# A change to a kernel

A Trainium2 kernel in Tile for eight cores. Each change is traced through the code before it is run; then its result is given, and at the end why.

## The inputs

From the reference program:

~~~python
kernel_name = 'mk_vit_tower_d1_tok_img256_r4_9e0397'
~~~

The reference program's inputs, by name, type and shape, before any split over the cores:

~~~text
x: bfloat16 [64, 128, 64, 3]
L0_tok_ln0_g: bfloat16 [192]
L0_tok_ln0_b: bfloat16 [192]
L0_tok_ln1_g: bfloat16 [128]
L0_tok_ln1_b: bfloat16 [128]
L0_tok_conv1_w: bfloat16 [128, 128, 5, 3]
L0_tok_conv1_b: bfloat16 [128]
L0_tok_conv2_w: bfloat16 [128, 128, 5, 2]
L0_tok_conv2_b: bfloat16 [128]
L0_tok_conv3_w: bfloat16 [256, 128, 5, 2]
L0_tok_conv3_b: bfloat16 [256]
L0_tok_out_w: bfloat16 [128, 64]
L0_tok_out_b: bfloat16 [64]
L0_attn_wqv_w: bfloat16 [1536, 64]
L0_attn_wqv_b: bfloat16 [1536]
L0_attn_wk: bfloat16 [8, 64]
L0_attn_fanin_w: bfloat16 [64, 64]
L0_attn_fanin_b: bfloat16 [64]
L0_ffn_router_w: bfloat16 [32, 64]
L0_ffn_router_b: bfloat16 [32]
L0_ffn_W1: bfloat16 [32, 64, 16]
L0_ffn_b1: bfloat16 [32, 16]
L0_ffn_W2: bfloat16 [32, 16, 64]
L0_ffn_b2: bfloat16 [32, 64]
~~~

## The kernel

This version passes the check below. Parts that the changes do not touch are left out, as marked.

~~~python
from contextlib import ExitStack
from concourse import mybir
import concourse.bass as bass
A = mybir.AluOpType
F = mybir.ActivationFunctionType
ET_ = mybir.EngineType
BF = mybir.dt.bfloat16
F32 = mybir.dt.float32
U32 = mybir.dt.uint32
NB = 8
NH = 8
EPS = 1e-5
TINY = 1e-12
BIG = 1e30
PARTS = [[0, 1, 2, 3, 4, 5, 6], [7]]
DMA_T = (0, 1, 2, 3, 4, 5)
COLD = 27000
FAST = 2
POOL_Z = 2
WARM = 7
URGENT = 0.9
POOL_LAST = 46
WIN = 16
GROUPS = [[0], [1], [2, 3], [4, 5], [6, 7]]
def input_shard_spec():
    return {"x": (("core_a", "core_b", "hbm"), None, None, None)}
class Op:
    __slots__ = ("engs", "cost", "fn", "deps", "prio", "acq", "rel", "lat", "eng", "start", "end", "slot", "seq", "users", "left", "res", "flex")
class Sched:
    def __init__(self):
        self.ops = []
        self.wr = {}
        self.rd = {}
        self.readers = {}
        self.prio = 0
        self.slots = {}
    def pool(self, name, n):
        self.slots[name] = n
    def add(self, eng, cost, fn, r=(), w=(), acq=None, rel=None, lat=200, prio=None, at=None, res=0, flex=False):
        o = Op()
        o.engs = eng if isinstance(eng, dict) else {eng: cost}
        o.cost, o.fn, o.acq, o.rel, o.lat = cost, fn, acq, rel or (), lat
        o.prio = self.prio if prio is None else prio
        o.eng = o.start = o.end = o.slot = None
        o.seq = len(self.ops)
        o.res = res
        o.flex = flex
        deps = set()
        for k in r:
            deps.update(self.wr.get(k, ()))
        for k in w:
            deps.update(self.wr.get(k, ()))
            deps.update(self.rd.get(k, ()))
        for tl in o.rel:
            for d in self.readers.setdefault(tl, []):
                if self.ops[d].engs.keys() != o.engs.keys():
                    deps.add(d)
            self.readers[tl].append(o.seq)
        if at is not None:
            o.start = at
        o.deps = deps
        for k in w:
            self.wr[k] = [o.seq]
            self.rd[k] = []
        for k in r:
            self.rd.setdefault(k, []).append(o.seq)
        self.ops.append(o)
        return o
    def join(self, key, keys):
        self.wr[key] = [d for k in keys for d in self.wr[k]]
        self.rd.setdefault(key, [])
    def run(self):
        ops = self.ops
# ... lines 74 to 82 left out
        def release_op(o):
            t = 0.0
            for d in o.deps:
                p = ops[d]
                same = p.eng in o.engs and len(o.engs) == 1
                t = max(t, p.end + (p.lat if not same else (0 if p.eng == "P" else 120)))
            rt[o.seq] = t
            for e in o.engs:
                ready[e].append(o)
# ... lines 92 to 113 left out
        while n_todo:
# ... lines 115 to 168 left out
            for tl in o.rel:
                tiles_left[tl] -= 1
                tl.last = max(getattr(tl, "last", 0.0), o.end + o.lat)
                if tiles_left[tl] == 0:
                    pk, i = holder[tl]
                    held[pk][i] = False
                    free_at[pk][i] = tl.last
            for u in o.users:
                u.left -= 1
                if u.left == 0:
                    release_op(u)
            n_todo -= 1
            done.append(o)
        done.sort(key=lambda o: (o.start, o.seq))
        return done
def c_act(n, psum=False, ptr=0):
    return ((61 if psum else 112) + 112 * ptr + n) / 1.2
def c_dve(n, psum=False, ptr=0, acc=1):
    return ((62 if psum else 66) + 58 * ptr + n / acc) / 0.96
def c_pe(n, k=1):
    return max(26.0, n / 1.95 + 2.5) * k
def c_tt(n):
    return 140 + 2.11 * n
class Lazy:
    def __init__(self, pool, shape, dt, name):
        self.pool, self.shape, self.dt, self.name, self.t = pool, shape, dt, name, None
        self.slot = None
    def __call__(self):
        if self.t is None:
            nm = self.name if self.slot is None else f"{self.slot[0]}{self.slot[1]}"
            self.t = self.pool.tile(self.shape, self.dt, name=nm)
        return self.t
def kernel(tc, ins, outs):
    nc = tc.nc
    out = outs[0][:]
    ins = {k: v[:] for k, v in ins.items()}
    V, S_, G, PE = nc.vector, nc.scalar, nc.gpsimd, nc.tensor
    with ExitStack() as st:
        cst = st.enter_context(tc.sbuf_pool(name="cst", bufs=1))
        dpool = st.enter_context(tc.sbuf_pool(name="dpool", bufs=1))
        psw = st.enter_context(tc.psum_pool(name="psw", bufs=1))
        sc = Sched()
        sc.pool("w", 4)
# ... lines 212 to 216 left out
        def sb(shape, dt=F32, name="t"):
            uid[0] += 1
            return cst.tile(shape, dt, name=f"{name}_{uid[0]}")
        ring = {}
        def rsb(shape, dt, name, i):
            if (name, i) not in ring:
                ring[name, i] = sb(shape, dt, name)
            return ring[name, i]
        def ps(shape, dt=F32):
            return Lazy(psw, shape, dt, "w")
        def load(key, at):
            o = sc.add({"L": 0}, 0, None, w=[key], at=at)
            return o
        S_.preload_act_table_set("exp_and_others")
        x_sb = sb([128, NB, 192], BF, "x")
        c1w = sb([128, 128, 15], BF, "c1w")
        c2w = sb([128, 128, 10], BF, "c2w")
        c3w = sb([128, 2, 128, 10], BF, "c3w")
        gb = sb([128, 4, 192], BF, "gb")
        cb = sb([128, 1], BF, "cb")
        cb2 = sb([128, 3], BF, "cb2")
        outw = sb([128, 64], BF, "outw")
        ob_bc = sb([128, 64], BF, "ob_bc")
        gcol = sb([128, 2], BF, "gcol")
        wqe = sb([128, 12, 65], BF, "wqe")
        wkc = sb([128, 4], BF, "wkc")
        wkT = sb([128, 8], BF, "wkT")
        misc = sb([128, 128], BF, "misc")
        WV = sb([65, 1024], BF, "WV")
        WQ = sb([65, NH, 2, 64], BF, "WQ")
        FW = sb([65, 96], BF, "FW")
        W1 = sb([128, 512], BF, "W1")
        W2 = sb([128, 4, 64], BF, "W2")
        B2 = sb([128, 64], BF, "B2")
        xr = ins["x"].rearrange("b t j d -> t b (j d)")
        nc.sync.dma_start(out=x_sb[:, 0:1], in_=xr[:, 0:1])
        nc.scalar.dma_start(out=c1w[:], in_=ins["L0_tok_conv1_w"].rearrange("o i h w -> o i (h w)"))
        def bcast(i, nm):
            src = ins["L0_tok_" + nm]
            nc.sync.dma_start(out=gb[:, i, 0:src.shape[0]], in_=src.partition_broadcast(128))
        bcast(0, "ln0_g")
        bcast(1, "ln0_b")
        nc.sync.dma_start(out=cb[:, 0:1], in_=ins["L0_tok_conv1_b"].unsqueeze(1))
        nc.scalar.dma_start(out=c2w[:], in_=ins["L0_tok_conv2_w"].rearrange("o i h w -> o i (h w)"))
        bcast(2, "ln1_g")
        bcast(3, "ln1_b")
        nc.sync.dma_start(out=cb2[:, 0:1], in_=ins["L0_tok_conv2_b"].unsqueeze(1))
        nc.sync.dma_start(out=cb2[:, 1:3], in_=ins["L0_tok_conv3_b"].rearrange("(a p) -> p a", p=128))
        nc.sync.dma_start(out=x_sb[:, 1:NB], in_=xr[:, 1:NB])
        nc.scalar.dma_start(out=c3w[:], in_=ins["L0_tok_conv3_w"].rearrange("(a o) i h w -> o a i (h w)", o=128))
        nc.sync.dma_start(out=wqe[:, :, 0:64], in_=ins["L0_attn_wqv_w"].rearrange("(c p) d -> p c d", p=128))
        nc.sync.dma_start(out=wqe[:, :, 64], in_=ins["L0_attn_wqv_b"].rearrange("(c p) -> p c", p=128))
        wkf = ins["L0_attn_wk"]
        nc.sync.dma_start(out=wkc[:], in_=wkf.flatten().rearrange("(c p) -> p c", p=128))
        nc.sync.dma_start(out=wkT[0:64], in_=wkf.rearrange("h w -> w h"))
        nc.sync.dma_start(out=wkT[64:128], in_=wkf.rearrange("h w -> w h"))
        nc.sync.dma_start(out=outw[:], in_=ins["L0_tok_out_w"])
        nc.sync.dma_start(out=ob_bc[:], in_=ins["L0_tok_out_b"].partition_broadcast(128))
        nc.sync.dma_start(out=gcol[:, 0:1], in_=ins["L0_tok_ln1_g"].unsqueeze(1))
        nc.sync.dma_start(out=gcol[:, 1:2], in_=ins["L0_tok_ln1_b"].unsqueeze(1))
        G.memset(misc[:], 0.0)
        G.memset(W1[:], 0.0)
        G.memset(B2[:], 0.0)
        nc.sync.dma_start(out=misc[0:64, 0:64], in_=ins["L0_attn_fanin_w"])
        nc.sync.dma_start(out=misc[64:96, 0:64], in_=ins["L0_ffn_router_w"])
        nc.sync.dma_start(out=misc[0:64, 64:65], in_=ins["L0_attn_fanin_b"].unsqueeze(1))
        nc.sync.dma_start(out=misc[64:96, 64:65], in_=ins["L0_ffn_router_b"].unsqueeze(1))
        nc.sync.dma_start(out=W1[0:64, :].rearrange("d (e h) -> d e h", h=16), in_=ins["L0_ffn_W1"].rearrange("e d h -> d e h"))
        nc.sync.dma_start(out=W1[64:65, :], in_=ins["L0_ffn_b1"].flatten().unsqueeze(0))
        nc.sync.dma_start(out=W2[:], in_=ins["L0_ffn_W2"].rearrange("e h d -> (e h) d").rearrange("(c p) d -> p c d", p=128))
        nc.sync.dma_start(out=B2[96:128, :], in_=ins["L0_ffn_b2"])
        for key, at in (("x0", 2400), ("gb0", 5650), ("c1w", 4150), ("cb", 6000), ("c2w", 5750), ("gb1", 6600), ("cb2", 7200), ("x", 9300),
                        ("c3w", 10570), ("wqe", 12500), ("wkc", 12800), ("wkT", 13300), ("outw", 14000), ("misc", 16000), ("ffn", 18000)):
            load(key, at)
        ident = sb([128, 128], BF, "ident")
        rot = sb([128, 128], BF, "rot")
        one4 = sb([65, 4], BF, "one4")
        iota = sb([128, 32], F32, "iota")
        mkt = sb([128, 512], BF, "mkt")
        cbf = sb([128, 4], F32, "cbf")
        gcf = sb([128, 2], F32, "gcf")
        xin1 = [sb([128, len(g), 68, 3], BF, "xin1") for g in GROUPS]
        xin2 = [sb([128, len(g), 68, 3], BF, "xin2") for g in GROUPS]
        xin3 = [sb([128, len(g), 68, 2], BF, "xin3") for g in GROUPS]
        XZ = [sb([128, 192], BF, "XZ") for _ in range(NB)]
        XT1 = [sb([65, 128], BF, "XT1") for _ in range(NB)]
        ZT = [sb([128, 128], BF, "ZT") for _ in range(NB)]
        ZZ = [sb([128, 128], BF, "ZZ") for _ in range(2)]
        X5 = [sb([128, 128], BF, "X5") for _ in range(2)]
        XO = [sb([128, 128], BF, "XO") for _ in range(NB)]
        OH = [sb([128, 128], BF, "OH") for _ in range(NB)]
        VF = [sb([128, NH, 65], BF, "VF") for _ in range(NB)]
        OUT = [sb([128, len(p), 64], BF, "OUT") for p in PARTS]
        EVERY = [sb([128, 8, len(p) * 64], BF, "EVERY") for p in PARTS]
        V.memset(one4[:], 0.0)
        V.memset(one4[64:65], 1.0)
        mhalf = sb([128, 1], F32, "mhalf")
        V.memset(mhalf[:], -0.5)
        G.memset(ident[:], 0.0)
        G.affine_select(out=ident[:], in_=ident[:], compare_op=A.not_equal, fill=1.0, base=0,
                        pattern=[[-1, 128]], channel_multiplier=1)
        load("ident", 1500)
        zero = sb([128, 512], BF, "zero")
        V.memset(zero[:], 0.0)
        load("zero", 700)
        wp = ps([128, 512])
        def warm():
            for _ in range(WARM):
                PE.matmul(wp()[:], zero[:, 0:128], zero[:], start=True, stop=True)
        sc.add("P", WARM * 427 / 1.55, warm, r=["zero"], w=[wp], acq=("w", wp), rel=[wp], prio=-2)
        def pads(g):
            for t in (xin1, xin2, xin3):
                G.memset(t[g][:, :, 0:2], 0.0)
                G.memset(t[g][:, :, 66:68], 0.0)
        pads(0)
        P_SETUP, = (0,)
        sc.prio = P_SETUP
        def setup_pool():
            G.tensor_copy(rot[:, 0:64], ident[:, 64:128])
            G.tensor_copy(rot[:, 64:128], ident[:, 0:64])
            for t in XZ[0:1]:
                G.memset(t[:], 0.0)
            for t in XT1[0:1]:
                G.memset(t[64:65], 1.0)
            for t in VF[0:1]:
                G.memset(t[:, :, 64:65], 1.0)
        sc.add("G", 900, setup_pool, r=["ident"], w=["setup0"])
        def setup(key, ops, prio, r=()):
            ks = []
            for i, (c, f) in enumerate(ops):
                sc.add("G", c, f, r=r, w=[(key, i)], prio=prio)
                ks.append((key, i))
            sc.join(key, ks)
        def ms(t, n, v):
            return (60 + 0.5 * n, lambda: G.memset(t, v))
        ops = []
        for g in range(1, len(GROUPS)):
            ops.append((500, lambda g=g: pads(g)))
        ops += [ms(t[:], 192, 0.0) for t in XZ[1:]]
        ops += [ms(t[64:65], 128, 1.0) for t in XT1[1:] + ZT]
        ops += [ms(t[:, :, 64:65], 8, 1.0) for t in VF[1:]]
        ops += [ms(t[:], 128, 0.0) for t in X5]
        ops += [(300, lambda t=t: (G.memset(t[:], 0.0), G.memset(t[:, 64:65], 1.0))) for t in ZZ]
        setup("setup1", ops, 2.5)
        ops = []
        for t in XO:
            ops += [(400, lambda t=t: (G.memset(t[64:96], 0.0), G.memset(t[64:65], 1.0)))]
        ops += [ms(t[:], 128, 0.0) for t in OH]
        ops.append((100, lambda: G.iota(iota[:], pattern=[[1, 32]], base=0, channel_multiplier=0, allow_small_or_imprecise_dtypes=True)))
        def mask():
            G.affine_select(out=mkt[:].rearrange("q (e h) -> q e h", h=16), in_=mkt[:].rearrange("q (e h) -> q e h", h=16),
                            compare_op=A.is_equal, fill=-BIG, base=-96, pattern=[[-1, 32], [0, 16]], channel_multiplier=1)
        sc.add("G", 250, lambda: G.memset(mkt[:], 0.0), w=["mk0"], prio=15)
        sc.add("G", 650, mask, r=["mk0"], w=["mk1"], prio=15)
        sc.add("G", 700, lambda: G.tensor_copy(W1[96:128, :], mkt[96:128, :]), r=["mk1", "ffn"], w=["mk2"], prio=15)
        setup("setup2", ops, 15, r=["mk2"])
        sc.add("A", 100, lambda: S_.copy(cbf[:, 0:1], cb[:]), r=["cb"], w=["cbf"])
        sc.add("A", 100, lambda: S_.copy(cbf[:, 1:4], cb2[:]), r=["cb2"], w=["cbf2"])
        sc.add("A", 100, lambda: S_.copy(gcf[:], gcol[:]), r=["outw"], w=["gcf"])
        def stats(srcs, key_r, n):
            m = len(srcs)
            mv = sb([128, m, 2], F32, "mv")
            s6 = sb([128, m, 6], F32, "s6")
            lg = sb([128, m], F32, "lg")
            r = sb([128, m], F32, "r")
            uid[0] += 1
            k = ("ln", uid[0])
            for i, s in enumerate(srcs):
                sc.add("V", c_dve(n), lambda i=i, s=s: V.bn_stats(s6[:, i], s), r=key_r, w=[(k, "s", i)], res=1 if i == 0 else 0)
            for i in range(m):
                sc.add("V", 75, lambda i=i: V.bn_aggr(mv[:, i], s6[:, i]), r=[(k, "s", i)], w=[(k, "m", i)])
            sc.add("V", 70, lambda: V.tensor_scalar(lg[:], mv[:, :, 1], EPS, None, op0=A.add), r=[(k, "m", i) for i in range(m)], w=[(k, "l")])
            sc.add("G", 345 + 160 * m, lambda: G.tensor_tensor(r[:], lg[:], mhalf[:].to_broadcast([128, m]), op=A.pow), r=[(k, "l")], w=[(k, "r")], res=-1)
            return mv, r, [(k, "m", i) for i in range(m)] + [(k, "r")]
        lnc = [0]
        def ln_apply(fast, dst, srcs, key_r, mv, r, kst, gi, n, key_w, extra=()):
            m = len(srcs)
            lnc[0] = (lnc[0] + 1) % 6
            tmp = rsb([128, 2, 192], F32, "lnt", lnc[0])[:, 0:m, 0:n]
            kt = ("lnt", lnc[0])
            rr = list(key_r) + kst + [f"gb{gi // 2}"] + list(extra)
            rr0 = [k for k in rr if k not in kst[-1:]]
            if fast:
                for b in range(m):
                    sc.add("V", c_dve(n, ptr=1), lambda b=b: V.scalar_tensor_tensor(tmp[:, b], srcs[b], mv[:, b, 0:1], gb[:, gi, 0:n], op0=A.subtract, op1=A.mult), r=rr0, w=[(kt, b)])
                    sc.add("V", c_dve(n, ptr=1), lambda b=b: V.scalar_tensor_tensor(dst[:, b], tmp[:, b], r[:, b:b + 1], gb[:, gi + 1, 0:n], op0=A.mult, op1=A.add), r=rr + [(kt, b)], w=[(key_w, b)])
            else:
                for b in range(m):
                    sc.add("G", 5.0 * n + 50, lambda b=b: G.tensor_scalar(tmp[:, b], srcs[b], mv[:, b, 0:1], r[:, b:b + 1], op0=A.subtract, op1=A.mult), r=rr, w=[(kt, b)])
                sc.add("G", c_tt(m * n), lambda: G.tensor_tensor(tmp, tmp, gb[:, gi, 0:n].unsqueeze(1).to_broadcast([128, m, n]), op=A.mult), r=[f"gb{gi // 2}"], w=[(kt, b) for b in range(m)])
                sc.add("G", c_tt(m * n), lambda: G.tensor_tensor(dst, tmp, gb[:, gi + 1, 0:n].unsqueeze(1).to_broadcast([128, m, n]), op=A.add), r=[(kt, b) for b in range(m)] + list(extra), w=[(key_w, b) for b in range(m)])
            return [(key_w, b) for b in range(m)]
        def conv_wT(name, views, key, prio):
            k = len(views)
            wt = sb([128, k, 128], BF, name)
            keys = []
            for g in range(0, k, 4):
                m = min(4, k - g)
                p = ps([128, 4, 128], BF)
                def tr(g=g, m=m, p=p):
                    for i in range(m):
                        PE.transpose(p()[:, i], views[g + i], ident[:])
                sc.add("P", c_pe(128, m), tr, r=[key, "ident"], w=[p], acq=("w", p), prio=prio)
                e = "VA"[(g // 4) % 2]
                cp = V.tensor_copy if e == "V" else S_.copy
                sc.add(e, c_dve(m * 128, True, acc=2) if e == "V" else c_act(m * 128, True), lambda g=g, m=m, p=p, cp=cp: cp(wt[:, g:g + m], p()[:, 0:m]), r=[p], w=[(name, g)], rel=[p], prio=prio)
                keys.append((name, g))
            return wt, keys
        zxs = {}
        W = {}
        def conv(g):
            bs = GROUPS[g]
            m = len(bs)
            fast = g <= FAST
            ext = ["setup1"] if g else []
            xk = "x0" if g == 0 else "x"
            srcs = [x_sb[:, b] for b in bs]
            mv, r, kst = stats(srcs, [xk], 192)
            kx = ln_apply(fast, xin1[g][:, :, 2:66].rearrange("p b j w -> p b (j w)"), srcs, [xk], mv, r, kst, 0, 192, ("xin1", g), ext)
            if g == 0:
                W["c1"] = conv_wT("c1T", [c1w[:, :, k] for k in range(15)], "c1w", -1)
                W["c2"] = conv_wT("c2T", [c2w[:, :, k] for k in range(10)], "c2w", 1)
                W["c3"] = conv_wT("c3T", [c3w[:, h, :, k] for h in range(2) for k in range(10)], "c3w", 2)
            c1T, k1 = W["c1"]
            p = ps([128, m, 64, 3])
            order = [(dj, 1) for dj in range(5)] + [(dj, dw) for dj in range(5) for dw in (0, 2)]
            step = 15 if g == 0 else 5 if m == 1 else 3
            for c in range(0, 15, step):
                def mm(c=c, p=p):
                    for n in range(c, c + step):
                        dj, dw = order[n]
                        o0, o1 = max(0, 1 - dw), min(3, 4 - dw)
                        PE.matmul(p()[:, :, :, o0:o1], c1T[:, dj * 3 + dw], xin1[g][:, :, dj:dj + 64, o0 + dw - 1:o1 + dw - 1],
                                  start=(n == 0), stop=(n == 14), skip_group_check=True)
                sc.add("P", c_pe(m * (192 if c < 5 and step < 15 else 140), step), mm, r=kx + k1 + ext, w=[p], acq=("w", p) if c == 0 else None)
            h = sb([128, m, 192], F32, "h1")
            kh = ("h1", g)
            sc.add("A", c_act(m * 192, True, 1), lambda p=p, h=h: S_.activation(h[:], p()[:].rearrange("p b j w -> p b (j w)"), F.Relu, bias=cbf[:, 0:1], scale=1.0), r=[p, "cbf"], w=[kh], rel=[p])
# ... lines 455 to 460 left out
                def mm(c=c, p=p):
                    for n in range(c, c + 2):
                        dj, dw = n // 2, n % 2
                        PE.matmul(p()[:], c2T[:, n], xin2[g][:, :, dj:dj + 64, dw:dw + 2], start=(n == 0), stop=(n == 9))
# ... lines 465 to 475 left out
                def mm(hf=hf, p=p):
                    for n in range(10):
                        dj, dw = n // 2, n % 2
                        PE.matmul(p()[:, hf], c3T[:, hf * 10 + n], xin3[g][:, :, dj:dj + 64, dw], start=(n == 0), stop=(n == 9))
# ... lines 480 to 489 left out
                    sc.add("V", c_dve(128, ptr=1, acc=2), lambda b=b, z=z, s=srcs, mv=mv: V.tensor_scalar(z[:, b], s[b], mv[:, b, 0:1], None, op0=A.subtract), r=kh + kst[:1], w=[("z3", g, b)])
# ... lines 491 to 494 left out
            def tr(pt=pt, z=z):
                for b in range(m):
                    PE.transpose(pt()[:, b], z[:, b], ident[:])
# ... lines 498 to 501 left out
            def mm(p=p, zT=zT):
                for b in range(m):
                    PE.matmul(p()[:, b], zT[:, b], W["outwg"][:], start=True, stop=True)
# ... lines 505 to 507 left out
                sc.add("V", c_dve(64, True, ptr=1), lambda p=p, h0=h0, r=r: V.scalar_tensor_tensor(h0[:, 0], p()[:, 0], r[:, 0:1], W["OB"][:], op0=A.mult, op1=A.add), r=[p, "OB"] + kst, w=[("h0", g)], rel=[p])
            else:
                sc.add("V", c_dve(m * 64, True), lambda p=p, h0=h0: V.tensor_tensor(h0[:], p()[:], W["OB"][:].unsqueeze(1).to_broadcast([128, m, 64]), op=A.add), r=[p, "OB"], w=[("h0", g)], rel=[p])
# ... lines 511 to 516 left out
                sc.add("G", 280, lambda i=i, b=b, h0=h0, hx=hx: G.tensor_tensor(hx[:], h0[:, i], XZ[b][:, 64:128], op=A.add), r=[("h0", g), ("xz", b)], w=[("hx", b)], prio=sc.prio + 0.5)
                zxs[b] = hx
        def safe(dst, src, shape, key_r, key_w):
            t1, t2 = sb(shape, F32, "sf"), sb(shape, F32, "sf")
            def f1():
                V.tensor_scalar(t1[:], src, -TINY, None, op0=A.is_gt)
                V.tensor_scalar(t2[:], src, TINY, None, op0=A.is_lt)
            sc.add("V", 150, f1, r=key_r, w=[(key_w, 1)])
            sc.add("V", 75, lambda: V.tensor_tensor(t1[:], t1[:], t2[:], op=A.mult), r=[(key_w, 1)], w=[(key_w, 2)])
            sc.add("V", 80, lambda: V.scalar_tensor_tensor(dst, t1[:], 3 * TINY, src, op0=A.mult, op1=A.add), r=[(key_w, 2)], w=[key_w])
        def attn_consts():
# ... lines 528 to 532 left out
            sc.add("V", c_dve(260), lambda: V.tensor_tensor(wqs[:], wqe[:, 0:4], rw[:].unsqueeze(2).to_broadcast([128, 4, 65]), op=A.mult), r=["rw", "wqe"], w=["wqs"])
            pq, pv = ps([65, 4, 128], BF), ps([65, 4, 128], BF)
            for p, src, kr in ((pq, wqs, "wqs"), (pv, wqe[:, 4:8], "wqe")):
                def tr(p=p, src=src):
                    for c in range(4):
                        PE.transpose(p()[:, c], src[:, c], ident[:])
                sc.add("P", c_pe(128, 4), tr, r=[kr], w=[p], acq=("w", p))
            for d in range(2):
                sc.add("A" if d == 0 else "V", c_act(512, True) if d == 0 else c_dve(512, True, acc=2), lambda d=d: (S_.copy if d == 0 else V.tensor_copy)(WQ[:, :, d, :], pq()[:].rearrange("p c (a w) -> p (c a) w", a=2)), r=[pq], w=[("WQ", d)], rel=[pq])
# ... lines 542 to 546 left out
            WKM = sb([128, 2, NH, 2, 2 * WIN - 1], BF, "WKM")
            C3 = sb([128, NH, 128], BF, "C3")
            nq = sb([128, 8], F32, "nq")
            def f():
                V.memset(WKM[:], 0.0)
                V.memset(C3[64:128], 0.0)
            sc.add("V", 1580, f, w=["wkm0"])
            def f():
                for th in range(2):
                    sl = slice(th * 64, th * 64 + 64)
                    V.tensor_copy(WKM[sl, 0, :, th, WIN - 1], awk[sl])
                    V.tensor_scalar(WKM[sl, 1, :, th, WIN - 1], awk[sl], 0.5, None, op0=A.mult)
                V.tensor_scalar(nq[:], awk[:], -0.5, None, op0=A.mult)
# ... lines 560 to 562 left out
        def proj_consts():
            outwg = sb([128, 64], BF, "outwg")
            b1c = sb([128, 128], BF, "b1c")
            OB = sb([128, 64], F32, "OB")
            W["outwg"], W["OB"] = outwg, OB
            sc.add("V", 140, lambda: V.tensor_scalar(outwg[:], outw[:], gcf[:, 0:1], None, op0=A.mult), r=["outw", "gcf"], w=["outwg"])
            sc.add("V", 140, lambda: V.tensor_copy(b1c[:], gcol[:, 1:2].to_broadcast([128, 128])), r=["outw"], w=["b1c"])
            p = ps([128, 64])
            sc.add("P", c_pe(64), lambda: PE.matmul(p()[:], b1c[:], outw[:], start=True, stop=True), r=["b1c"], w=[p], acq=("w", p))
            sc.add("V", 135, lambda: V.tensor_tensor(OB[:], p()[:], ob_bc[:], op=A.add), r=[p], w=["OB"], rel=[p])
        def late_consts():
            p = ps([128, 8, 128], BF)
            def tr():
                for c in range(4):
                    PE.transpose(p()[0:65, c], wqe[:, 8 + c], ident[:])
                PE.transpose(p()[:, 4], misc[:], ident[:])
            sc.add("P", c_pe(128, 5), tr, r=["wqe", "misc"], w=[p], acq=("w", p))
            sc.add("A", c_act(512, True), lambda: S_.copy(WV[:, 512:1024].rearrange("p (c w) -> p c w", w=128), p()[0:65, 0:4]), r=[p], w=["WVb"], rel=[p])
            def f():
                V.tensor_copy(FW[:], p()[0:65, 4, 0:96])
            sc.add("V", 140, f, r=[p], w=["FW0"], rel=[p])
            sc.add("V", 100, lambda: V.tensor_scalar(FW[0:64, 0:64], FW[0:64, 0:64], 0.5, None, op0=A.mult), r=["FW0"], w=["FW"])
        qs, xTs = {}, {}
        def pre(b):
            su = "setup0" if b == 0 else "setup1"
            p = ps([128, 128])
            def f(p=p):
                PE.matmul(p()[:], XZ[b][:, 64:192], ident[:], start=True, stop=False)
                PE.matmul(p()[:], XZ[b][:, 0:128], rot[:], start=False, stop=True)
# ... lines 592 to 595 left out
                sc.add("V", 130, lambda: V.tensor_copy(XT1[b][0:64], xT[0:64].rearrange("p a t -> p (a t)")), r=[("xT", b), su], w=[("XT1", b)])
            else:
                sc.add("G", 350, lambda: G.tensor_copy(XT1[b][0:64], xT[0:64].rearrange("p a t -> p (a t)")), r=[("xT", b), su], w=[("XT1", b)])
            q = sb([128, NH, 128], BF, "q")
            for g in range(2):
                p = ps([128, 4, 128])
                def f(g=g, p=p):
                    for h in range(4):
                        PE.matmul(p()[:, h], WQ[:, g * 4 + h].rearrange("p a w -> p (a w)"), XT1[b][:], start=True, stop=True)
                sc.add("P", c_pe(128, 4), f, r=[("XT1", b), ("WQ", 0), ("WQ", 1)], w=[p], acq=("w", p))
                sc.add("A", c_act(512, True), lambda g=g, p=p: S_.copy(q[:, g * 4:g * 4 + 4], p()[:]), r=[p], w=[("q", b, g)], rel=[p])
            p2 = ps([128, 512])
            sc.add("P", c_pe(512), lambda: PE.matmul(p2()[:], XT1[b][:], WV[:, 0:512], start=True, stop=True), r=[("XT1", b), "WVf"], w=[p2], acq=("w", p2), prio=sc.prio + 1)
            sc.add("A", c_act(512, True), lambda: S_.copy(VF[b][:, :, 0:64], p2()[:].rearrange("p (h w) -> p h w", w=64)), r=[p2, su], w=[("VF", b)], rel=[p2], prio=sc.prio + 1)
            p3 = ps([128, 512])
            vb = sb([128, 512], BF, "vb")
            sc.add("P", c_pe(512), lambda: PE.matmul(p3()[:], XT1[b][:], WV[:, 512:1024], start=True, stop=True), r=[("XT1", b), "WVb"], w=[p3], acq=("w", p3), prio=sc.prio + 1)
            sc.add("A", c_act(512, True), lambda: S_.copy(vb[:], p3()[:]), r=[p3], w=[("vb", b)], rel=[p3], prio=sc.prio + 1)
            qs[b], xTs[b] = (q, vb), xT
        Ss = {}
        def l1(b):
            q, xT = qs[b][0], xTs[b]
            S = Lazy(psw, [128, NH, 2, 64], F32, "S")
# ... lines 619 to 622 left out
            def nmax():
                return sum(D.slot[0] != "DA" for D in units)
            for g in range(2):
                def init(g=g):
                    n = nmax()
                    for h in range(4 * g, 4 * g + 4):
                        PE.matmul(S()[:, h, :, 0:n], q[:, h], W["C3"][:, h, 0:2 * n].rearrange("p (a t) -> p a t", a=2), start=(h % 4 == 0), stop=False, skip_group_check=True)
                        PE.matmul(S()[:, h, :, 0:n], W["C3"][:, h], xT[:, :, 0:n], start=False, stop=False, skip_group_check=True)
                sc.add("P", c_pe(96, 8), init, r=kq + ["WKM"], w=[S], acq=("S", S) if g == 0 else None)
            for n in range(64):
                D = Lazy(dpool, [128, NH, 128], BF, "D")
                units.append(D)
                def ew(D=D):
                    act = D.slot[0] == "DA"
                    k = "a" if act else "m"
                    c = D.col = cnt[k] + (nmax() if act else 0)
                    cnt[k] += 1
                    xv = xT[:, 0, c:c + 1]
                    if act:
                        S_.activation(D()[:], q[:], F.Abs, bias=xv, scale=-1.0)
                    elif D.slot[0] == "DG":
                        G.tensor_scalar(D()[:], q[:], xv, None, op0=A.max)
                    else:
                        V.tensor_scalar(D()[:], q[:], xv, None, op0=A.max)
                engs = {"V": 396, "A": 1040}
                if b < NB - 1 or n <= POOL_LAST:
                    engs["G"] = 2814
                sc.add(engs, 396, ew, r=kq, w=[D], acq=({"V": "DV", "G": "DG", "A": "DA"}, D), lat=190)
                def mm(D=D):
                    j = D.col % WIN
                    c0 = D.col - j
                    act = D.slot[0] == "DA"
                    for h in range(NH):
                        PE.matmul(S()[:, h, :, c0:c0 + WIN], D()[:, h], W["WKM"][:, 1 if act else 0, h, :, WIN - 1 - j:2 * WIN - 1 - j], start=False, stop=True, skip_group_check=True)
                sc.add("P", 208, mm, r=[D, "WKM", (S, "init")], w=[(S, n)], rel=[D], lat=190)
                sc.ops[-1].deps.update(sc.wr[S])
        pt_ = {b: (i, p.index(b)) for i, p in enumerate(PARTS) for b in p}
        def exchange(i):
            with tc.collective(replica_groups=[list(range(8))], shared_outs=[EVERY[i][:]], sems=1) as cc:
                (recv,) = cc.sems
                inc = cc.remote_dma_broadcast_einops(EVERY[i][:], OUT[i][:].rearrange("p b w -> p (b w)"), remote_sem=recv, repeat="R p f -> S p R f")
                cc.wait_inc(recv, inc, acquire=[EVERY[i][:]])
            ov = out.rearrange("(r b) t w -> t r b w", b=NB)
            for j, b in enumerate(PARTS[i]):
                eng = nc.scalar if b == NB - 1 else nc.sync
                eng.dma_start(out=ov[:, :, b], in_=EVERY[i][:, :, j * 64:j * 64 + 64])
        def post(b):
            last = b == NB - 1
            vb = qs[b][1]
            S = Ss[b]
            Sv = lambda: S()[:].rearrange("p h a t -> p h (a t)")
            E = rsb([128, NH, 128], BF, "E", b % 2)
            if last:
                for g in range(2):
                    sc.add("A", c_act(512, True), lambda g=g: S_.activation(E[:, 4 * g:4 * g + 4], Sv()[:, 4 * g:4 * g + 4], F.Exp, scale=-0.25), r=[(S, n) for n in range(64)], w=[("E", b % 2, g)], rel=[S])
            else:
                sc.add("A", c_act(1024, True), lambda: S_.activation(E[:], Sv(), F.Exp, scale=-0.25), r=[(S, n) for n in range(64)], w=[("E", b % 2, 0), ("E", b % 2, 1)], rel=[S])
            rden = sb([128, NH], F32, "rden")
            P = rsb([128, NH, 64], BF, "P", b % 2)
            bfs = rsb([128, NH, 65], F32, "bfs", b % 2)
            pb = [ps([128, 4, 65]), ps([128, 4, 65])]
            for g in range(2):
                def f(g=g):
                    for h in range(4):
                        PE.matmul(pb[g]()[:, h], E[:, 4 * g + h], VF[b][:, 4 * g + h], start=(h == 0), stop=False, skip_group_check=True)
                    PE.matmul(pb[g]()[:, :, 64], XT1[b][:], one4[:], start=False, stop=True, skip_group_check=True)
                sc.add("P", c_pe(65, 4) + 140, f, r=[("E", b % 2, g), ("VF", b)], w=[pb[g]], acq=("w", pb[g]))
                if not last:
                    sc.add("A", c_act(260, True), lambda g=g: S_.copy(bfs[:, 4 * g:4 * g + 4], pb[g]()[:]), r=[pb[g]], w=[("bfs", b % 2, g)], rel=[pb[g]])
            if not last:
                sc.add("V", 100, lambda: V.reciprocal(rden[:], bfs[:, :, 64]), r=[("bfs", b % 2, 0), ("bfs", b % 2, 1)], w=[("rden", b, 0), ("rden", b, 1)])
            VB = rsb([128, NH, 64], BF, "VB", b % 2)
            rb = lambda g, n: rden[:, g:g + n].unsqueeze(2).to_broadcast([128, n, 64])
            vb3 = vb[:].rearrange("p (h w) -> p h w", w=64)
            if last:
                for g in range(2):
                    hs = slice(4 * g, 4 * g + 4)
                    sc.add("V", 100, lambda g=g, hs=hs: V.reciprocal(rden[:, hs], pb[g]()[:, :, 64]), r=[pb[g]], w=[("rden", b, g)], rel=[pb[g]])
                    sc.add("V", c_dve(256, True), lambda g=g, hs=hs: V.tensor_tensor(P[:, hs], pb[g]()[:, :, 0:64], rb(4 * g, 4), op=A.mult), r=[pb[g], ("rden", b, g)], w=[("P", b % 2, g)], rel=[pb[g]])
                    e, eng = ("G", G) if g == 0 else ("V", V)
                    sc.add(e, c_tt(256) if g == 0 else c_dve(256), lambda g=g, hs=hs, eng=eng: eng.tensor_tensor(VB[:, hs], vb3[:, hs], rb(4 * g, 4), op=A.mult), r=[("vb", b), ("rden", b, g)], w=[("VB", b % 2, g)])
            else:
                for g in range(2):
                    sc.add("G", c_tt(256), lambda g=g: G.tensor_tensor(P[:, 4 * g:4 * g + 4], bfs[:, 4 * g:4 * g + 4, 0:64], rb(4 * g, 4), op=A.mult), r=[("bfs", b % 2, g), ("rden", b, g)], w=[("P", b % 2, g)])
                sc.add("G", c_tt(512), lambda: G.tensor_tensor(VB[:], vb3, rb(0, 8), op=A.mult), r=[("vb", b), ("rden", b, 0), ("rden", b, 1)], w=[("VB", b % 2, 0), ("VB", b % 2, 1)])
            ET = rsb([128, NH, 128], BF, "ET", b % 2)
            if b in DMA_T:
                sc.add("Q", 2000, lambda: nc.sync.dma_start_transpose(out=ET[:], in_=E[:].rearrange("p h t -> p (h t)")), r=[("E", b % 2, 0), ("E", b % 2, 1)], w=[("ET", b % 2, 0), ("ET", b % 2, 1)], lat=2600)
            else:
                for g in range(2):
                    pt = ps([128, 4, 128], BF)
                    def f(g=g, pt=pt):
                        for h in range(4):
                            PE.transpose(pt()[:, h], E[:, 4 * g + h], ident[:])
                    sc.add("P", c_pe(128, 4), f, r=[("E", b % 2, g)], w=[pt], acq=("w", pt))
                    sc.add("A", c_act(512, True), lambda g=g, pt=pt: S_.copy(ET[:, 4 * g:4 * g + 4], pt()[:]), r=[pt], w=[("ET", b % 2, g)], rel=[pt])
            j = b % 2
            if last:
                po = ps([64, 128])
                eg = sb([64, 128], F32, "egT")
                for g in range(2):
                    def f(g=g):
                        for h in range(4 * g, 4 * g + 4):
                            PE.matmul(po()[:], P[:, h], ident[:], start=(h == 0), stop=False)
                    sc.add("P", c_pe(128, 4), f, r=[("P", j, g)] + ([po] if g else []), w=[po], acq=None if g else ("w", po))
                for g in range(2):
                    def f(g=g):
                        for h in range(4 * g, 4 * g + 4):
                            PE.matmul(po()[:], VB[:, h], ET[:, h], start=False, stop=(h == NH - 1))
                    sc.add("P", c_pe(128, 4), f, r=[("ET", j, g), ("VB", j, g), po], w=[po])
                sc.add("A", c_act(128, True), lambda: S_.activation(eg[:], po()[:], F.Tanh, scale=0.851), r=[po], w=[("eg", b)], rel=[po])
                sc.add("V", c_dve(128, True), lambda: V.scalar_tensor_tensor(ZT[b][0:64], eg[:], 1.0, po()[:], op0=A.add, op1=A.mult), r=[po, ("eg", b), "setup1"], w=[("ZT", b)], rel=[po])
            else:
                po = ps([128, 64])
                def f():
                    for h in range(NH):
                        PE.matmul(po()[:], ident[:], P[:, h], start=(h == 0), stop=False)
                sc.add("P", c_pe(64, 8), f, r=[("P", b % 2, 0), ("P", b % 2, 1)], w=[po], acq=("w", po))
                def f():
                    for h in range(NH):
                        PE.matmul(po()[:], ET[:, h], VB[:, h], start=False, stop=(h == NH - 1))
                sc.add("P", c_pe(64, 8), f, r=[("ET", b % 2, 0), ("ET", b % 2, 1), ("VB", b % 2, 0), ("VB", b % 2, 1)], w=[po])
                eg = sb([128, 64], F32, "eg")
                sc.add("A", c_act(64, True), lambda: S_.activation(eg[:], po()[:], F.Tanh, scale=0.851), r=[po], w=[("eg", b)], rel=[po])
                sc.add("V", 135, lambda: V.scalar_tensor_tensor(ZZ[j][:, 0:64], eg[:], 1.0, po()[:], op0=A.add, op1=A.mult), r=[po, ("eg", b), "setup1"], w=[("zz", j)], rel=[po])
                if b in DMA_T:
                    sc.add("Q", 1300, lambda: nc.sync.dma_start_transpose(out=ZT[b][:], in_=ZZ[j][:]), r=[("zz", j)], w=[("ZT", b)], lat=2200)
                else:
                    pz = ps([128, 128], BF)
                    sc.add("P", c_pe(128), lambda: PE.transpose(pz()[:], ZZ[j][:], ident[:]), r=[("zz", j)], w=[pz], acq=("w", pz))
                    sc.add("A", c_act(128, True), lambda: S_.copy(ZT[b][0:64], pz()[0:64]), r=[pz, "setup1"], w=[("ZT", b)], rel=[pz])
            py = ps([128, 64])
            sc.add("P", c_pe(64), lambda: PE.matmul(py()[:], ZT[b][0:65], FW[:, 0:64], start=True, stop=True), r=[("ZT", b), "FW"], w=[py], acq=("w", py))
            h1 = sb([128, 64], F32, "hh")
            sc.add("V", 135, lambda: V.tensor_tensor(h1[:], py()[:], zxs[b][:], op=A.add), r=[py, ("hx", b)], w=[("hh", b)], rel=[py])
            mv, r, kst = stats([h1[:]], [("hh", b)], 64)
            pn, pe_ = ("V", V) if last else ("G", G)
            sc.add(pn, 225 if last else 370, lambda: pe_.tensor_scalar(X5[j][:, 0:64], h1[:], mv[:, 0, 0:1], r[:, 0:1], op0=A.subtract, op1=A.mult), r=[("hh", b), "setup1"] + kst, w=[("x5", j)])
            px = ps([128, 128], BF)
            sc.add("P", c_pe(128), lambda: PE.transpose(px()[:], X5[j][:], ident[:]), r=[("x5", j)], w=[px], acq=("w", px))
            sc.add("A", c_act(128, True), lambda: S_.copy(XO[b][0:64], px()[0:64]), r=[px, "setup2"], w=[("XO", b)], rel=[px])
            pl = ps([128, 32])
            sc.add("P", c_pe(32), lambda: PE.matmul(pl()[:], XO[b][0:65], FW[:, 64:96], start=True, stop=True), r=[("XO", b), "FW"], w=[pl], acq=("w", pl))
            m8 = sb([128, 8], F32, "m8")
            i8 = sb([128, 8], U32, "i8")
            fi = sb([128, 1], F32, "fi")
            sc.add("V", 102, lambda: V.max(m8[:], pl()[:]), r=[pl], w=[("m8", b)], rel=[pl])
            sc.add("V", 102, lambda: V.max_index(i8[:], m8[:], pl()[:]), r=[("m8", b), pl], w=[("i8", b)], rel=[pl])
            sc.add(pn, 69 if last else 100, lambda: pe_.tensor_copy(fi[:], i8[:, 0:1]), r=[("i8", b)], w=[("fi", b)])
            sc.add(pn, 146 if last else 210, lambda: pe_.tensor_scalar(OH[b][:, 96:128], iota[:], fi[:], None, op0=A.is_equal), r=[("fi", b), "setup2"], w=[("OH", b)])
            p4 = ps([128, 128], BF)
            sc.add("P", c_pe(128), lambda: PE.transpose(p4()[:], OH[b][:], ident[:]), r=[("OH", b)], w=[p4], acq=("w", p4))
            sc.add("A", c_act(128, True), lambda: S_.copy(XO[b][96:128], p4()[96:128]), r=[p4], w=[("XOh", b)], rel=[p4])
            HT = rsb([128, 4, 128], BF, "HT", b % 2)
            n = 2 if last else 4
            for k, c0 in enumerate(range(0, 4, n)):
                ph = ps([128, n, 128])
                def f(c0=c0, ph=ph):
                    for c in range(n):
                        PE.matmul(ph()[:, c], W1[:, (c0 + c) * 128:(c0 + c + 1) * 128], XO[b][:], start=True, stop=True)
                sc.add("P", c_pe(128, n), f, r=[("XO", b), ("XOh", b), "setup2"], w=[ph], acq=("w", ph))
                kw = [("HT", b % 2, k)] if last else [("HT", b % 2, 0), ("HT", b % 2, 1)]
                if k == 0:
                    sc.add("A", c_act(n * 128, True), lambda c0=c0, ph=ph: S_.activation(HT[:, c0:c0 + n], ph()[:], F.Relu), r=[ph], w=kw, rel=[ph])
                else:
                    sc.add("V", c_dve(n * 128, True), lambda c0=c0, ph=ph: V.tensor_scalar(HT[:, c0:c0 + n], ph()[:], 0.0, None, op0=A.max), r=[ph], w=kw, rel=[ph])
            pf = ps([128, 64])
            sc.add("P", c_pe(64), lambda: PE.matmul(pf()[:], XO[b][:], B2[:], start=True, stop=False), r=[("XO", b), ("XOh", b), "ffn"], w=[pf], acq=("w", pf))
            def f():
                for c in range(4):
                    PE.matmul(pf()[:], HT[:, c], W2[:, c], start=False, stop=(c == 3))
            sc.add("P", c_pe(64, 4), f, r=[("HT", b % 2, 0), ("HT", b % 2, 1)], w=[pf])
            sc.add("V", 135, lambda: V.scalar_tensor_tensor(OUT[pt_[b][0]][:, pt_[b][1]], pf()[:], 0.0, h1[:], op0=A.max, op1=A.add), r=[pf, ("hh", b)], w=[("OUT", b)], rel=[pf])
        pr = [0]
        def stage(f, *a):
            pr[0] += 10
            sc.prio = pr[0]
            f(*a)
        sc.prio = 0
        proj_consts()
        conv(0)
        sc.prio = 3
        attn_consts()
        late_consts()
        sc.prio = 0.5
        pre(0)
        stage(conv, 1)
# ... lines 810 to 825 left out
        for b in GROUPS[4]:
            stage(pre, b)
        for b in range(4, NB):
            stage(l1, b)
            if b == NB - 1:
                pr[0] -= 25
            stage(post, b)
# ... lines 833 to 841 left out
~~~

## The check

Each version is built for the chip and then run in the instruction-level simulator with its race detector on. The run must end, and the outputs must be finite and agree with the reference within bounds. A version can fail by a data race, a semaphore race, a deadlock, NaN or inf, wrong values, a read of memory that it has not written, or a refusal by the build. The simulator fills memory that was never written with NaN and refuses most reads of bytes that still belong to an earlier tile. Tile gives a tile its slot at its first write; tiles of one tag take their slots in the order in which the code first writes them, while other ready work may be reordered; a deadlock over slots is found when the kernel is built.

## Change 1, to the kernel above

~~~diff
--- before.py
+++ after.py
@@ -248,6 +248,7 @@
         W1 = sb([128, 512], BF, "W1")
         W2 = sb([128, 4, 64], BF, "W2")
         B2 = sb([128, 64], BF, "B2")
+        rb_bc = sb([128, 32], BF, "rb_bc")
         xr = ins["x"].rearrange("b t j d -> t b (j d)")
         nc.sync.dma_start(out=x_sb[:, 0:1], in_=xr[:, 0:1])
         nc.scalar.dma_start(out=c1w[:], in_=ins["L0_tok_conv1_w"].rearrange("o i h w -> o i (h w)"))
@@ -283,6 +284,7 @@
         nc.sync.dma_start(out=misc[64:96, 64:65], in_=ins["L0_ffn_router_b"].unsqueeze(1))
         nc.sync.dma_start(out=W1[0:64, :].rearrange("d (e h) -> d e h", h=16), in_=ins["L0_ffn_W1"].rearrange("e d h -> d e h"))
         nc.sync.dma_start(out=W1[64:65, :], in_=ins["L0_ffn_b1"].flatten().unsqueeze(0))
+        nc.sync.dma_start(out=rb_bc[:], in_=ins["L0_ffn_router_b"].partition_broadcast(128))
         nc.sync.dma_start(out=W2[:], in_=ins["L0_ffn_W2"].rearrange("e h d -> (e h) d").rearrange("(c p) d -> p c d", p=128))
         nc.sync.dma_start(out=B2[96:128, :], in_=ins["L0_ffn_b2"])
         for key, at in (("x0", 2400), ("gb0", 5650), ("c1w", 4150), ("cb", 6000), ("c2w", 5750), ("gb1", 6600), ("cb2", 7200), ("x", 9300),
@@ -292,6 +294,7 @@
         rot = sb([128, 128], BF, "rot")
         one4 = sb([65, 4], BF, "one4")
         iota = sb([128, 32], F32, "iota")
+        iotu = sb([128, 32], U32, "iotu")
         mkt = sb([128, 512], BF, "mkt")
         cbf = sb([128, 4], F32, "cbf")
         gcf = sb([128, 2], F32, "gcf")
@@ -361,8 +364,10 @@
         ops = []
         for t in XO:
             ops += [(400, lambda t=t: (G.memset(t[64:96], 0.0), G.memset(t[64:65], 1.0)))]
-        ops += [ms(t[:], 128, 0.0) for t in OH]
+        ops += [ms(t[:], 128, 0.0) for t in OH[:-1]]
+        ops.append((300, lambda: (G.memset(OH[NB - 1][:], 0.0), G.memset(OH[NB - 1][:, 64:65], 1.0))))
         ops.append((100, lambda: G.iota(iota[:], pattern=[[1, 32]], base=0, channel_multiplier=0, allow_small_or_imprecise_dtypes=True)))
+        ops.append((100, lambda: G.iota(iotu[:], pattern=[[1, 32]], base=0, channel_multiplier=0)))
         def mask():
             G.affine_select(out=mkt[:].rearrange("q (e h) -> q e h", h=16), in_=mkt[:].rearrange("q (e h) -> q e h", h=16),
                             compare_op=A.is_equal, fill=-BIG, base=-96, pattern=[[-1, 32], [0, 16]], channel_multiplier=1)
@@ -680,13 +685,19 @@
             rden = sb([128, NH], F32, "rden")
             P = rsb([128, NH, 64], BF, "P", b % 2)
             bfs = rsb([128, NH, 65], F32, "bfs", b % 2)
-            pb = [ps([128, 4, 65]), ps([128, 4, 65])]
+            if last:
+                pS = Lazy(psw, [128, NH, 2, 64], F32, "S")
+                pb = [lambda g=g: pS()[:, 4 * g:4 * g + 4].rearrange("p h a t -> p (h a t)")[:, 0:260].rearrange("p (h w) -> p h w", w=65) for g in range(2)]
+                tb, slots = [pS, pS], [("S", pS), None]
+            else:
+                pb = [ps([128, 4, 65]), ps([128, 4, 65])]
+                tb, slots = pb, [("w", p) for p in pb]
             for g in range(2):
                 def f(g=g):
                     for h in range(4):
                         PE.matmul(pb[g]()[:, h], E[:, 4 * g + h], VF[b][:, 4 * g + h], start=(h == 0), stop=False, skip_group_check=True)
                     PE.matmul(pb[g]()[:, :, 64], XT1[b][:], one4[:], start=False, stop=True, skip_group_check=True)
-                sc.add("P", c_pe(65, 4) + 140, f, r=[("E", b % 2, g), ("VF", b)], w=[pb[g]], acq=("w", pb[g]))
+                sc.add("P", c_pe(65, 4) + 140, f, r=[("E", b % 2, g), ("VF", b)], w=[pb[g]], acq=slots[g])
                 if not last:
                     sc.add("A", c_act(260, True), lambda g=g: S_.copy(bfs[:, 4 * g:4 * g + 4], pb[g]()[:]), r=[pb[g]], w=[("bfs", b % 2, g)], rel=[pb[g]])
             if not last:
@@ -697,8 +708,8 @@
             if last:
                 for g in range(2):
                     hs = slice(4 * g, 4 * g + 4)
-                    sc.add("V", 100, lambda g=g, hs=hs: V.reciprocal(rden[:, hs], pb[g]()[:, :, 64]), r=[pb[g]], w=[("rden", b, g)], rel=[pb[g]])
-                    sc.add("V", c_dve(256, True), lambda g=g, hs=hs: V.tensor_tensor(P[:, hs], pb[g]()[:, :, 0:64], rb(4 * g, 4), op=A.mult), r=[pb[g], ("rden", b, g)], w=[("P", b % 2, g)], rel=[pb[g]])
+                    sc.add("V", 100, lambda g=g, hs=hs: V.reciprocal(rden[:, hs], pb[g]()[:, :, 64]), r=[pb[g]], w=[("rden", b, g)], rel=[tb[g]])
+                    sc.add("V", c_dve(256, True), lambda g=g, hs=hs: V.tensor_tensor(P[:, hs], pb[g]()[:, :, 0:64], rb(4 * g, 4), op=A.mult), r=[pb[g], ("rden", b, g)], w=[("P", b % 2, g)], rel=[tb[g]])
                     e, eng = ("G", G) if g == 0 else ("V", V)
                     sc.add(e, c_tt(256) if g == 0 else c_dve(256), lambda g=g, hs=hs, eng=eng: eng.tensor_tensor(VB[:, hs], vb3[:, hs], rb(4 * g, 4), op=A.mult), r=[("vb", b), ("rden", b, g)], w=[("VB", b % 2, g)])
             else:
@@ -756,23 +767,43 @@
             h1 = sb([128, 64], F32, "hh")
             sc.add("V", 135, lambda: V.tensor_tensor(h1[:], py()[:], zxs[b][:], op=A.add), r=[py, ("hx", b)], w=[("hh", b)], rel=[py])
             mv, r, kst = stats([h1[:]], [("hh", b)], 64)
-            pn, pe_ = ("V", V) if last else ("G", G)
-            sc.add(pn, 225 if last else 370, lambda: pe_.tensor_scalar(X5[j][:, 0:64], h1[:], mv[:, 0, 0:1], r[:, 0:1], op0=A.subtract, op1=A.mult), r=[("hh", b), "setup1"] + kst, w=[("x5", j)])
-            px = ps([128, 128], BF)
-            sc.add("P", c_pe(128), lambda: PE.transpose(px()[:], X5[j][:], ident[:]), r=[("x5", j)], w=[px], acq=("w", px))
-            sc.add("A", c_act(128, True), lambda: S_.copy(XO[b][0:64], px()[0:64]), r=[px, "setup2"], w=[("XO", b)], rel=[px])
             pl = ps([128, 32])
-            sc.add("P", c_pe(32), lambda: PE.matmul(pl()[:], XO[b][0:65], FW[:, 64:96], start=True, stop=True), r=[("XO", b), "FW"], w=[pl], acq=("w", pl))
+            if last:
+                xc = sb([128, 64], BF, "xc")
+                XC = sb([64, 128], BF, "XC")
+                lt = sb([128, 32], F32, "lt")
+                sc.add("V", c_dve(64, ptr=1, acc=2), lambda: V.tensor_scalar(xc[:], h1[:], mv[:, 0, 0:1], None, op0=A.subtract), r=[("hh", b)] + kst[:1], w=[("xc", b)], prio=sc.prio - 0.5)
+                px = ps([64, 128], BF)
+                sc.add("P", c_pe(128), lambda: PE.transpose(px()[:], xc[:], ident[:]), r=[("xc", b)], w=[px], acq=("w", px))
+                sc.add("A", c_act(128, True), lambda: S_.copy(XC[:], px()[:]), r=[px], w=[("XC", b)], rel=[px])
+                sc.add("P", c_pe(32), lambda: PE.matmul(pl()[:], XC[:], FW[0:64, 64:96], start=True, stop=True), r=[("XC", b), "FW"], w=[pl], acq=("w", pl))
+                sc.add("V", c_dve(64, ptr=2, acc=2), lambda: V.tensor_scalar(OH[b][:, 0:64], h1[:], mv[:, 0, 0:1], r[:, 0:1], op0=A.subtract, op1=A.mult), r=[("hh", b), "setup2"] + kst, w=[("x5", j)])
+                sc.add("V", 155, lambda: V.scalar_tensor_tensor(lt[:], pl()[:], r[:, 0:1], rb_bc[:], op0=A.mult, op1=A.add), r=[pl, "ffn"] + kst, w=[("lt", b)], rel=[pl])
+                logits, kl, rl = lt, ("lt", b), []
+            else:
+                sc.add("G", 545, lambda: G.tensor_scalar(X5[j][:, 0:64], h1[:], mv[:, 0, 0:1], r[:, 0:1], op0=A.subtract, op1=A.mult), r=[("hh", b), "setup1"] + kst, w=[("x5", j)])
+                px = ps([128, 128], BF)
+                sc.add("P", c_pe(128), lambda: PE.transpose(px()[:], X5[j][:], ident[:]), r=[("x5", j)], w=[px], acq=("w", px))
+                sc.add("A", c_act(128, True), lambda: S_.copy(XO[b][0:64], px()[0:64]), r=[px, "setup2"], w=[("XO", b)], rel=[px])
+                sc.add("P", c_pe(32), lambda: PE.matmul(pl()[:], XO[b][0:65], FW[:, 64:96], start=True, stop=True), r=[("XO", b), "FW"], w=[pl], acq=("w", pl))
+                logits, kl, rl = pl, pl, [pl]
+            lv = lambda: (logits() if logits is pl else logits)[:]
             m8 = sb([128, 8], F32, "m8")
             i8 = sb([128, 8], U32, "i8")
-            fi = sb([128, 1], F32, "fi")
-            sc.add("V", 102, lambda: V.max(m8[:], pl()[:]), r=[pl], w=[("m8", b)], rel=[pl])
-            sc.add("V", 102, lambda: V.max_index(i8[:], m8[:], pl()[:]), r=[("m8", b), pl], w=[("i8", b)], rel=[pl])
-            sc.add(pn, 69 if last else 100, lambda: pe_.tensor_copy(fi[:], i8[:, 0:1]), r=[("i8", b)], w=[("fi", b)])
-            sc.add(pn, 146 if last else 210, lambda: pe_.tensor_scalar(OH[b][:, 96:128], iota[:], fi[:], None, op0=A.is_equal), r=[("fi", b), "setup2"], w=[("OH", b)])
+            sc.add("V", 102, lambda: V.max(m8[:], lv()), r=[kl], w=[("m8", b)], rel=rl)
+            sc.add("V", 102, lambda: V.max_index(i8[:], m8[:], lv()), r=[("m8", b), kl], w=[("i8", b)], rel=rl)
+            if last:
+                sc.add("V", 105, lambda: V.tensor_tensor(OH[b][:, 96:128], iotu[:], i8[:, 0:1].to_broadcast([128, 32]), op=A.is_equal), r=[("i8", b), "setup2"], w=[("OH", b)])
+            else:
+                fi = sb([128, 1], F32, "fi")
+                sc.add("G", 150, lambda: G.tensor_copy(fi[:], i8[:, 0:1]), r=[("i8", b)], w=[("fi", b)])
+                sc.add("G", 330, lambda: G.tensor_scalar(OH[b][:, 96:128], iota[:], fi[:], None, op0=A.is_equal), r=[("fi", b), "setup2"], w=[("OH", b)])
             p4 = ps([128, 128], BF)
-            sc.add("P", c_pe(128), lambda: PE.transpose(p4()[:], OH[b][:], ident[:]), r=[("OH", b)], w=[p4], acq=("w", p4))
-            sc.add("A", c_act(128, True), lambda: S_.copy(XO[b][96:128], p4()[96:128]), r=[p4], w=[("XOh", b)], rel=[p4])
+            sc.add("P", c_pe(128), lambda: PE.transpose(p4()[:], OH[b][:], ident[:]), r=[("OH", b)] + ([("x5", j)] if last else []), w=[p4], acq=("w", p4))
+            if last:
+                sc.add("A", c_act(128, True), lambda: S_.copy(XO[b][:], p4()[:]), r=[p4, "setup2"], w=[("XO", b), ("XOh", b)], rel=[p4])
+            else:
+                sc.add("A", c_act(128, True), lambda: S_.copy(XO[b][96:128], p4()[96:128]), r=[p4], w=[("XOh", b)], rel=[p4])
             HT = rsb([128, 4, 128], BF, "HT", b % 2)
             n = 2 if last else 4
             for k, c0 in enumerate(range(0, 4, n)):
~~~

### Trace

1. The diff, hunk by hunk.
   - Adds the tile `rb_bc` [128,32] BF.
   - Adds a DMA on `nc.sync` that broadcasts `L0_ffn_router_b` into `rb_bc`.
   - Adds `iotu` [128,32] U32.
   - Splits the `OH` memsets: `OH[7]` also gets 1.0 in column 64. Adds a `G.iota` into `iotu`.
   - In `post`, for `last` only: the two "w" tiles behind `pb` become two views of one "S" tile `pS`, with slots `[("S", pS), None]` and releases through `tb`.
   - The reciprocal and the `P` multiply now release `tb[g]`.
   - The router chain for `last`: new `xc`, `XC`, `lt`; the logits are scaled after the matmul; `OH[7]` carries the normalised row, and one transpose fills all of `XO[7]`. The other batches keep their chain with new costs.

2. `rb_bc`: who writes it before `lt`? The line `nc.sync.dma_start(out=rb_bc[:], in_=ins["L0_ffn_router_b"].partition_broadcast(128))` writes all 128x32 elements. The source is one-dimensional, as is `L0_tok_out_b` in the `ob_bc` load. The reader is the `scalar_tensor_tensor` with `rb_bc[:]`, scheduled after the key "ffn". That key is only a time estimate, but the real wait is produced from the tile access. The growth is 64 bytes per partition. No fault here.

3. `iotu` and the equality test. `G.iota(iotu[:], pattern=[[1, 32]], ...)` writes 0 to 31 as U32 in an operation of "setup2". The reader `V.tensor_tensor(OH[b][:, 96:128], iotu[:], i8[:, 0:1].to_broadcast([128, 32]), op=A.is_equal)` has r=`("i8", b)` and "setup2". Both inputs are U32 in SBUF. The Trainium skill's VectorE page says integers are computed in FP32 and are exact below 2^24, so indices up to 31 compare exactly. The result is 0 or 1 in BF.

4. `OH[7]`: are all its columns written before the transpose? Columns 0:64 get the normalised `h1` under key `("x5", j)`. Column 64 gets 1.0, columns 65:96 keep 0.0 from the memset, and columns 96:128 get the one-hot. The transpose has `("OH", b)` and `("x5", j)` in r, so it follows both. The copy to `XO[b][:]` then gives rows 0:64 as x, row 64 as ones, rows 65:96 as zeros and rows 96:128 as the one-hot. That is what the older two copies and the memsets built.

5. Router values for `last`. `xc` is `h1 - mean`, whose 64 columns are transposed into `px` [64,128] BF and copied to `XC`. The matmul `PE.matmul(pl()[:], XC[:], FW[0:64, 64:96], ...)` contracts over 64 partitions that match on both sides. `lt` is `pl * r + rb_bc`, which is the same expression as the weight product of the normalised row plus the bias. `m8` and `i8` then read `lt` in SBUF with key `("lt", b)`. Rounding differs slightly because `xc` is rounded before scaling; nothing here points to a gross difference.

6. Is `pl` released correctly? For `last` its only reader is the `lt` operation with `rel=[pl]`, and `rl` is empty for the maxima. `px` is released by the `XC` copy. For the other batches `rl = [pl]` gives the same two releases as before. The lambda `lv` calls `logits()` only where `logits is pl`, so a tile is never called as a function.

7. Slots of `pS`. It is [128,8,2,64] F32, which is 4096 bytes per partition, or two banks. Heads 0 to 3 are 4 x 128 x 4 = 2048 bytes, so group 0 would lie in the first bank and group 1 in the second, and the `start=(h == 0)` of one group would not clear the other's bits. Group 1 has no `acq`. Could it be emitted before group 0 has the slot? It waits on `("E", 1, 1)`, whose Exp follows that of group 0 on A at equal priority. The choice among ready operations lies in the part of `run` that is left out, so no verdict rests on it. The four V operations release `pS`, and the last of them frees it.

8. Keys. `w=[pb[g]]` now uses a function object as key, distinct for each g because the list builds two lambdas. Functions hash, and the readers name the same `pb[g]`. `acq` and `rel` use `pS`, a `Lazy` that can carry `slot` and `last`. The dependency bookkeeping holds.

9. Shape of the view. The line is `pS()[:, 4 * g:4 * g + 4].rearrange("p h a t -> p h (a t)")[:, 0:260].rearrange("p (h w) -> p h w", w=65)`. By hand for g=0: `pS()` is [128,8,2,64]; the slice gives [128,4,2,64]; the first rearrange groups only a and t, so it gives [128,4,128], three dimensions. Then `[:, 0:260]` indexes the second dimension, which is 4 long, not a flat run of 512. Does the second rearrange repair it? Its left side `p (h w)` names two axes, while the operand has three. Even a clipped slice, [128,4,128], cannot match that pattern. For g=1 the shapes are the same.

10. When is that line run? Lambdas are not evaluated at `sc.add`. The first evaluation is `PE.matmul(pb[g]()[:, h], E[:, 4 * g + h], ...)` in the emission of group 0 for b=7, h=0. Batch 7 is in `NB`, so the path `last` is always taken. The 260-column flat run that the later `w=65` needs would require h, a and t in one group, and the printed pattern keeps h apart. Either the slice past 4 or the rank mismatch stops the construction, before any simulation.

11. Remaining places. The changed costs 545, 150 and 330 alter only what `run` plans: the order, the slots, and the engine of an operation that names several. The reciprocal and multiply read through the same view and would meet the same error. The value-path steps above found no race and no unwritten read.

12. Weighing. The view in step 9 is met on every schedule, while the kernel is being constructed. The order of the two groups in step 7 is only a possible concern and would come later. The forecast is that the build stops at the `rearrange` of `pb` for the last batch.

Verdict before the run: the build refuses it (chance of passing: 14 in 100).

### Result

The version passed the check.

## Why change 1 passed

A near version was refused by the build:

~~~text
AssertionError: tensor_tensor on nc.gpsimd: is_equal with in0 dt.uint32, in1 dt.uint32 and out dt.bfloat16 has no Pool-engine datapath: with a floating-point out the Pool engine runs only pow, or add, subtract and mult on floating-point inputs (neuron-cc: NCC_IBIR766 "the Pool engine only supports pow/add/subtract/mult for float TensorTensor", or NCC_IXCG966 / NCC_IXCG083 when in0 is a 32- or 64-bit integer); use nc.vector.tensor_tensor
~~~

From that version to this one:

~~~diff
--- before.py
+++ after.py
@@ -294,5 +294,6 @@
         rot = sb([128, 128], BF, "rot")
         one4 = sb([65, 4], BF, "one4")
-        iota = sb([128, 32], U32, "iota")
+        iota = sb([128, 32], F32, "iota")
+        iotu = sb([128, 32], U32, "iotu")
         mkt = sb([128, 512], BF, "mkt")
         cbf = sb([128, 4], F32, "cbf")
@@ -367,4 +368,5 @@
         ops.append((300, lambda: (G.memset(OH[NB - 1][:], 0.0), G.memset(OH[NB - 1][:, 64:65], 1.0))))
         ops.append((100, lambda: G.iota(iota[:], pattern=[[1, 32]], base=0, channel_multiplier=0, allow_small_or_imprecise_dtypes=True)))
+        ops.append((100, lambda: G.iota(iotu[:], pattern=[[1, 32]], base=0, channel_multiplier=0)))
         def mask():
             G.affine_select(out=mkt[:].rearrange("q (e h) -> q e h", h=16), in_=mkt[:].rearrange("q (e h) -> q e h", h=16),
@@ -766,5 +768,4 @@
             sc.add("V", 135, lambda: V.tensor_tensor(h1[:], py()[:], zxs[b][:], op=A.add), r=[py, ("hx", b)], w=[("hh", b)], rel=[py])
             mv, r, kst = stats([h1[:]], [("hh", b)], 64)
-            pn, pe_ = ("V", V) if last else ("G", G)
             pl = ps([128, 32])
             if last:
@@ -792,5 +793,10 @@
             sc.add("V", 102, lambda: V.max(m8[:], lv()), r=[kl], w=[("m8", b)], rel=rl)
             sc.add("V", 102, lambda: V.max_index(i8[:], m8[:], lv()), r=[("m8", b), kl], w=[("i8", b)], rel=rl)
-            sc.add(pn, 105 if last else 210, lambda: pe_.tensor_tensor(OH[b][:, 96:128], iota[:], i8[:, 0:1].to_broadcast([128, 32]), op=A.is_equal), r=[("i8", b), "setup2"], w=[("OH", b)])
+            if last:
+                sc.add("V", 105, lambda: V.tensor_tensor(OH[b][:, 96:128], iotu[:], i8[:, 0:1].to_broadcast([128, 32]), op=A.is_equal), r=[("i8", b), "setup2"], w=[("OH", b)])
+            else:
+                fi = sb([128, 1], F32, "fi")
+                sc.add("G", 150, lambda: G.tensor_copy(fi[:], i8[:, 0:1]), r=[("i8", b)], w=[("fi", b)])
+                sc.add("G", 330, lambda: G.tensor_scalar(OH[b][:, 96:128], iota[:], fi[:], None, op0=A.is_equal), r=[("fi", b), "setup2"], w=[("OH", b)])
             p4 = ps([128, 128], BF)
             sc.add("P", c_pe(128), lambda: PE.transpose(p4()[:], OH[b][:], ident[:]), r=[("OH", b)] + ([("x5", j)] if last else []), w=[p4], acq=("w", p4))
~~~

The most exposed place is the one-hot comparison. The near version had U32 `iota` and, through `pn, pe_`, sent `pe_.tensor_tensor(OH[b][:, 96:128], iota[:], i8[:, 0:1].to_broadcast([128, 32]), op=A.is_equal)` to Pool for every batch but the last. The build refused it: `is_equal with in0 dt.uint32, in1 dt.uint32 and out dt.bfloat16 has no Pool-engine datapath`. That rule comes from the message, which itself points to `nc.vector.tensor_tensor`.

Here the U32 form runs only under `if last:` as `V.tensor_tensor` on `iotu`. The other batches keep F32 `iota`, copy the index with `G.tensor_copy(fi[:], i8[:, 0:1])` and compare with `G.tensor_scalar(..., iota[:], fi[:], None, op0=A.is_equal)`, as the kernel did before the change.

The other new risk, the `pb` view, also holds: each group is 4 x 2 x 64 = 512 F32, exactly 2048 bytes, and 4 x 65 = 260 of them are used, so each group stays inside one bank, provided that the tile starts on a bank boundary. `skip_group_check` and `start=(h == 0)` per group therefore concern separate banks.

On a chip. No chip run of this version is shown, and a pass in the simulator leaves that open.

The trace in hindsight. Steps 9 and 10 went wrong, and the claim in step 11 that the reciprocal and multiply "would meet the same error" and the forecast in step 12 rest on them and fall with them. Step 9 cited `rearrange("p h a t -> p h (a t)")`, the pattern of `Sv`, for the new view. The slice `[:, 0:260]` and the following `"p (h w) -> p h w", w=65` work only on a flat run of 512; with h, a and t in one group, 260 = 4 x 65 fits. The run built this view, so the three-dimensional reading cannot be right. Rereading the `pb` line against its own two later operations would have shown this.

Step 3 tested the Vector equality only for exactness and never asked which engines may run `is_equal` on U32; the `if last:` / `else:` split answers that. Step 12's other worry, group 1 with no `acq`, did not fail in this run; its ordering depends partly on the part of `run` left out. Steps 2, 4, 5, 6 and 8 stand.

To carry over. When a comparison is changed to a `tensor_tensor` on integer operands, check for each batch which engine the code selects, since `tensor_tensor` on Pool refuses a U32 `is_equal` with a bf16 output. When a flattened view seems impossible, recheck its pattern against the slice and split that follow it.
